# Splitting the input load and the first layer-norm pass into two halves

A Trainium2 kernel in raw Bass, reviewed for correctness before it was run.

## The reference

~~~python
import numpy as np
import jax
import jax.numpy as jnp
def _softmax(x, axis=-1):
    return jax.nn.softmax(x, axis=axis)
def _gelu(x):
    return jax.nn.gelu(x, approximate=True)
def _silu(x):
    return jax.nn.silu(x)
def _sigmoid(x):
    return jax.nn.sigmoid(x)
def _layernorm(x, axis=-1, eps=1e-05):
    m = jnp.mean(x, axis=axis, keepdims=True)
    v = jnp.var(x, axis=axis, keepdims=True)
    return (x - m) / jnp.sqrt(v + eps)
def _scatter_add(tgt, idx, src, axis=0):
    return tgt.at[idx].add(src)
def _segment_sum(src, seg, n):
    return jax.ops.segment_sum(src, seg, n)
kernel_name = 'mk_prb_d1_jaxref_r8_616b84'
def setup_inputs(seed: int=0):
    np.random.seed(seed)
    _w = jnp.asarray
    def _L0_attn_setup():
        import math
        import jax, jax.numpy as jnp
        import numpy as np
        NUM_BUCKETS = 32
        MAX_DISTANCE = 128
        def relative_position_bucket(relative_position, num_buckets=NUM_BUCKETS, max_distance=MAX_DISTANCE):
            num_buckets = num_buckets // 2
            rel_buckets = (relative_position > 0).astype(jnp.int32) * num_buckets
            rp = jnp.abs(relative_position)
            max_exact = num_buckets // 2
            is_small = rp < max_exact
            rp_large = max_exact + (jnp.log(rp.astype(jnp.float32) / max_exact) / math.log(max_distance / max_exact) * (num_buckets - max_exact)).astype(jnp.int32)
            rp_large = jnp.minimum(rp_large, num_buckets - 1)
            return rel_buckets + jnp.where(is_small, rp, rp_large)
        def compute_bias(q_len, k_len, rel_bias_table):
            ctx = jnp.arange(q_len)[:, None]
            mem = jnp.arange(k_len)[None, :]
            buckets = relative_position_bucket(mem - ctx)
            bias = rel_bias_table[buckets]
            return jnp.transpose(bias, (2, 0, 1))[None]
        key = jax.random.key(seed)
        k1, k2, k3, k4 = jax.random.split(key, 4)
        B, N, E, H = (4, 256, 128, 16)
        x = jax.random.normal(k1, (B, N, E), dtype=jnp.float32)
        w_qkv = jax.random.normal(k2, (3 * E, E), dtype=jnp.float32) * E ** (-0.5)
        w_proj = jax.random.normal(k3, (E, E), dtype=jnp.float32) * E ** (-0.5)
        b_proj = jnp.zeros((E,), dtype=jnp.float32)
        rel_bias_table = jax.random.normal(k4, (NUM_BUCKETS, H), dtype=jnp.float32)
        return {'x': x, 'w_qkv': w_qkv, 'w_proj': w_proj, 'b_proj': b_proj, 'rel_bias_table': rel_bias_table}
    _L0_attn_in = _L0_attn_setup()
    def _L0_ffn_setup():
        import jax, jax.numpy as jnp
        import numpy as np
        D = 128
        LW = 16
        DEPTH = 8
        NN = 2 ** DEPTH - 1
        NL = 2 ** DEPTH
        B, S = (2, 128)
        def _fff(x, nw, nb, w1, b1, w2, b2, act):
            node = jnp.zeros(x.shape[:2], dtype=jnp.int32)
            for _ in range(DEPTH):
                logit = jnp.einsum('bsd,bsd->bs', x, nw[node]) + nb[node]
                node = 2 * node + 1 + (logit > 0).astype(jnp.int32)
            leaf = node - NN
            h = act(jnp.einsum('bsd,bsdl->bsl', x, w1[leaf]) + b1[leaf])
            return jnp.einsum('bsl,bsld->bsd', h, w2[leaf]) + b2[leaf]
        def _forward(x, q_nw, q_nb, q_w1, q_b1, q_w2, q_b2, k_nw, k_nb, k_w1, k_b1, k_w2, k_b2, v_nw, v_nb, v_w1, v_b1, v_w2, v_b2, f_nw, f_nb, f_w1, f_b1, f_w2, f_b2):
            mu = jnp.mean(x, -1, keepdims=True)
            sd = jnp.std(x, -1, ddof=1, keepdims=True)
            xn = (x - mu) / jnp.sqrt(sd + 1e-05)
            relu = jax.nn.relu
            q = _fff(xn, q_nw, q_nb, q_w1, q_b1, q_w2, q_b2, relu)
            k = _fff(xn, k_nw, k_nb, k_w1, k_b1, k_w2, k_b2, relu)
            v = _fff(xn, v_nw, v_nb, v_w1, v_b1, v_w2, v_b2, relu)
            att = jax.nn.softmax(jnp.einsum('bqd,bkd->bqk', q, k) / jnp.sqrt(jnp.float32(D)), axis=-1)
            y = xn + jnp.einsum('bqk,bkd->bqd', att, v)
            gelu = lambda t: jax.nn.gelu(t, approximate=False)
            return y + _fff(y, f_nw, f_nb, f_w1, f_b1, f_w2, f_b2, gelu)
        def _make_fff_params(key, scale_in, scale_leaf):
            ks = jax.random.split(key, 4)
            nw = jax.random.normal(ks[0], (NN, D), jnp.float32) * scale_in
            nb = jnp.zeros((NN,), jnp.float32)
            w1 = jax.random.normal(ks[1], (NL, D, LW), jnp.float32) * scale_in
            b1 = jax.random.normal(ks[2], (NL, LW), jnp.float32) * 0.01
            w2 = jax.random.normal(ks[3], (NL, LW, D), jnp.float32) * scale_leaf
            b2 = jnp.zeros((NL, D), jnp.float32)
            return (nw, nb, w1, b1, w2, b2)
        key = jax.random.key(seed)
        kx, kq, kk, kv, kf = jax.random.split(key, 5)
        s_in = 1.0 / np.sqrt(D)
        s_lf = 1.0 / np.sqrt(LW)
        inp = {'x': jax.random.normal(kx, (B, S, D), jnp.float32)}
        for name, kk_ in (('q', kq), ('k', kk), ('v', kv), ('f', kf)):
            nw, nb, w1, b1, w2, b2 = _make_fff_params(kk_, s_in, s_lf)
            inp.update({f'{name}_nw': nw, f'{name}_nb': nb, f'{name}_w1': w1, f'{name}_b1': b1, f'{name}_w2': w2, f'{name}_b2': b2})
        return inp
    _L0_ffn_in = _L0_ffn_setup()
    _d = {'L0_attn_x': _L0_attn_in['x'], 'L0_attn_w_qkv': _L0_attn_in['w_qkv'], 'L0_attn_w_proj': _L0_attn_in['w_proj'], 'L0_attn_b_proj': _L0_attn_in['b_proj'], 'L0_attn_rel_bias_table': _L0_attn_in['rel_bias_table'], 'L0_ffn_q_nw': _L0_ffn_in['q_nw'], 'L0_ffn_q_nb': _L0_ffn_in['q_nb'], 'L0_ffn_q_w1': _L0_ffn_in['q_w1'], 'L0_ffn_q_b1': _L0_ffn_in['q_b1'], 'L0_ffn_q_w2': _L0_ffn_in['q_w2'], 'L0_ffn_q_b2': _L0_ffn_in['q_b2'], 'L0_ffn_k_nw': _L0_ffn_in['k_nw'], 'L0_ffn_k_nb': _L0_ffn_in['k_nb'], 'L0_ffn_k_w1': _L0_ffn_in['k_w1'], 'L0_ffn_k_b1': _L0_ffn_in['k_b1'], 'L0_ffn_k_w2': _L0_ffn_in['k_w2'], 'L0_ffn_k_b2': _L0_ffn_in['k_b2'], 'L0_ffn_v_nw': _L0_ffn_in['v_nw'], 'L0_ffn_v_nb': _L0_ffn_in['v_nb'], 'L0_ffn_v_w1': _L0_ffn_in['v_w1'], 'L0_ffn_v_b1': _L0_ffn_in['v_b1'], 'L0_ffn_v_w2': _L0_ffn_in['v_w2'], 'L0_ffn_v_b2': _L0_ffn_in['v_b2'], 'L0_ffn_f_nw': _L0_ffn_in['f_nw'], 'L0_ffn_f_nb': _L0_ffn_in['f_nb'], 'L0_ffn_f_w1': _L0_ffn_in['f_w1'], 'L0_ffn_f_b1': _L0_ffn_in['f_b1'], 'L0_ffn_f_w2': _L0_ffn_in['f_w2'], 'L0_ffn_f_b2': _L0_ffn_in['f_b2']}
    _x0 = _d['L0_attn_x']
    _d['L0_attn_x'] = jax.random.normal(jax.random.fold_in(jax.random.key(seed), 1), (4, 512, 128), dtype=_x0.dtype)
    del _x0
    return _d
def reference(L0_attn_x, L0_attn_w_qkv, L0_attn_w_proj, L0_attn_b_proj, L0_attn_rel_bias_table, L0_ffn_q_nw, L0_ffn_q_nb, L0_ffn_q_w1, L0_ffn_q_b1, L0_ffn_q_w2, L0_ffn_q_b2, L0_ffn_k_nw, L0_ffn_k_nb, L0_ffn_k_w1, L0_ffn_k_b1, L0_ffn_k_w2, L0_ffn_k_b2, L0_ffn_v_nw, L0_ffn_v_nb, L0_ffn_v_w1, L0_ffn_v_b1, L0_ffn_v_w2, L0_ffn_v_b2, L0_ffn_f_nw, L0_ffn_f_nb, L0_ffn_f_w1, L0_ffn_f_b1, L0_ffn_f_w2, L0_ffn_f_b2):
    def _L0_attn_ref(x, w_qkv, w_proj, b_proj, rel_bias_table):
        import math
        import jax, jax.numpy as jnp
        import numpy as np
        NUM_BUCKETS = 32
        MAX_DISTANCE = 128
        def relative_position_bucket(relative_position, num_buckets=NUM_BUCKETS, max_distance=MAX_DISTANCE):
            num_buckets = num_buckets // 2
            rel_buckets = (relative_position > 0).astype(jnp.int32) * num_buckets
            rp = jnp.abs(relative_position)
            max_exact = num_buckets // 2
            is_small = rp < max_exact
            rp_large = max_exact + (jnp.log(rp.astype(jnp.float32) / max_exact) / math.log(max_distance / max_exact) * (num_buckets - max_exact)).astype(jnp.int32)
            rp_large = jnp.minimum(rp_large, num_buckets - 1)
            return rel_buckets + jnp.where(is_small, rp, rp_large)
        def compute_bias(q_len, k_len, rel_bias_table):
            ctx = jnp.arange(q_len)[:, None]
            mem = jnp.arange(k_len)[None, :]
            buckets = relative_position_bucket(mem - ctx)
            bias = rel_bias_table[buckets]
            return jnp.transpose(bias, (2, 0, 1))[None]
        B, N, C = x.shape
        H = rel_bias_table.shape[1]
        D = C // H
        scale = D ** (-0.5)
        qkv = x @ w_qkv.T
        qkv = qkv.reshape(B, N, 3, H, D)
        q, k, v = (jnp.transpose(qkv, (2, 0, 3, 1, 4))[i] for i in range(3))
        scores = jnp.einsum('bhqd,bhkd->bhqk', q, k) * scale
        scores = scores + compute_bias(N, N, rel_bias_table)
        attn = jax.nn.softmax(scores, axis=-1)
        out = jnp.einsum('bhqk,bhkd->bhqd', attn, v)
        out = jnp.transpose(out, (0, 2, 1, 3)).reshape(B, N, C)
        out = out @ w_proj.T + b_proj
        return out
    def _L0_ffn_ref(x, q_nw, q_nb, q_w1, q_b1, q_w2, q_b2, k_nw, k_nb, k_w1, k_b1, k_w2, k_b2, v_nw, v_nb, v_w1, v_b1, v_w2, v_b2, f_nw, f_nb, f_w1, f_b1, f_w2, f_b2):
        import jax, jax.numpy as jnp
        import numpy as np
        D = 128
        LW = 16
        DEPTH = 8
        NN = 2 ** DEPTH - 1
        NL = 2 ** DEPTH
        B, S = (2, 128)
        def _fff(x, nw, nb, w1, b1, w2, b2, act):
            node = jnp.zeros(x.shape[:2], dtype=jnp.int32)
            for _ in range(DEPTH):
                logit = jnp.einsum('bsd,bsd->bs', x, nw[node]) + nb[node]
                node = 2 * node + 1 + (logit > 0).astype(jnp.int32)
            leaf = node - NN
            h = act(jnp.einsum('bsd,bsdl->bsl', x, w1[leaf]) + b1[leaf])
            return jnp.einsum('bsl,bsld->bsd', h, w2[leaf]) + b2[leaf]
        def _forward(x, q_nw, q_nb, q_w1, q_b1, q_w2, q_b2, k_nw, k_nb, k_w1, k_b1, k_w2, k_b2, v_nw, v_nb, v_w1, v_b1, v_w2, v_b2, f_nw, f_nb, f_w1, f_b1, f_w2, f_b2):
            mu = jnp.mean(x, -1, keepdims=True)
            sd = jnp.std(x, -1, ddof=1, keepdims=True)
            xn = (x - mu) / jnp.sqrt(sd + 1e-05)
            relu = jax.nn.relu
            q = _fff(xn, q_nw, q_nb, q_w1, q_b1, q_w2, q_b2, relu)
            k = _fff(xn, k_nw, k_nb, k_w1, k_b1, k_w2, k_b2, relu)
            v = _fff(xn, v_nw, v_nb, v_w1, v_b1, v_w2, v_b2, relu)
            att = jax.nn.softmax(jnp.einsum('bqd,bkd->bqk', q, k) / jnp.sqrt(jnp.float32(D)), axis=-1)
            y = xn + jnp.einsum('bqk,bkd->bqd', att, v)
            gelu = lambda t: jax.nn.gelu(t, approximate=False)
            return y + _fff(y, f_nw, f_nb, f_w1, f_b1, f_w2, f_b2, gelu)
        def _make_fff_params(key, scale_in, scale_leaf):
            ks = jax.random.split(key, 4)
            nw = jax.random.normal(ks[0], (NN, D), jnp.float32) * scale_in
            nb = jnp.zeros((NN,), jnp.float32)
            w1 = jax.random.normal(ks[1], (NL, D, LW), jnp.float32) * scale_in
            b1 = jax.random.normal(ks[2], (NL, LW), jnp.float32) * 0.01
            w2 = jax.random.normal(ks[3], (NL, LW, D), jnp.float32) * scale_leaf
            b2 = jnp.zeros((NL, D), jnp.float32)
            return (nw, nb, w1, b1, w2, b2)
        return _forward(x, q_nw, q_nb, q_w1, q_b1, q_w2, q_b2, k_nw, k_nb, k_w1, k_b1, k_w2, k_b2, v_nw, v_nb, v_w1, v_b1, v_w2, v_b2, f_nw, f_nb, f_w1, f_b1, f_w2, f_b2)
    x = L0_attn_x
    xn = _layernorm(x, axis=-1)
    x = x + _L0_attn_ref(xn, L0_attn_w_qkv, L0_attn_w_proj, L0_attn_b_proj, L0_attn_rel_bias_table) + _L0_ffn_ref(xn, L0_ffn_q_nw, L0_ffn_q_nb, L0_ffn_q_w1, L0_ffn_q_b1, L0_ffn_q_w2, L0_ffn_q_b2, L0_ffn_k_nw, L0_ffn_k_nb, L0_ffn_k_w1, L0_ffn_k_b1, L0_ffn_k_w2, L0_ffn_k_b2, L0_ffn_v_nw, L0_ffn_v_nb, L0_ffn_v_w1, L0_ffn_v_b1, L0_ffn_v_w2, L0_ffn_v_b2, L0_ffn_f_nw, L0_ffn_f_nb, L0_ffn_f_w1, L0_ffn_f_b1, L0_ffn_f_w2, L0_ffn_f_b2)
    return x
_drawn_inputs = setup_inputs
def setup_inputs(seed=0):
    import zlib
    import numpy as np
    out = dict(_drawn_inputs(seed))
    spreads = {'L0_attn_b_proj': (0.0, 0.1),
     'L0_ffn_q_nb': (0.0, 0.1),
     'L0_ffn_q_b2': (0.0, 0.1),
     'L0_ffn_k_nb': (0.0, 0.1),
     'L0_ffn_k_b2': (0.0, 0.1),
     'L0_ffn_v_nb': (0.0, 0.1),
     'L0_ffn_v_b2': (0.0, 0.1),
     'L0_ffn_f_nb': (0.0, 0.1),
     'L0_ffn_f_b2': (0.0, 0.1)}
    factors = {'L0_ffn_q_b1': 8.0, 'L0_ffn_k_b1': 8.0, 'L0_ffn_v_b1': 6.972, 'L0_ffn_f_b1': 8.0}
    for name, (base, spread) in spreads.items():
        noise = np.random.default_rng([zlib.crc32(name.encode()), seed]).standard_normal(out[name].shape)
        drawn = base * np.exp(spread * noise) if base else spread * noise
        out[name] = jnp.asarray(drawn.astype(out[name].dtype))
    for name, factor in factors.items():
        out[name] = (out[name] * factor).astype(out[name].dtype)
    return out
~~~

## The kernel before

This version passed the check below.

Parts that the change does not touch are left out, as marked.

~~~python
from contextlib import ExitStack
import concourse.bass as bass
from concourse import mybir
F32 = mybir.dt.float32
F32R = mybir.dt.float32r
BF16 = mybir.dt.bfloat16
I32 = mybir.dt.int32
ALU = mybir.AluOpType
ACT = mybir.ActivationFunctionType
X = mybir.AxisListType.X
P = 128
NB, NS = 4, 512
KT = NS // P
NT = NB * KT
H, D = 16, 8
HG = 4
HR = P // HG
NG = H // HG
BUCKETS = 32
SAT = 92
WIN = P + 2 * SAT
STRIP = 2 * NS - P
LEAVES, LW, NODES = 256, 16, 256
LB = P // LW
BLK = LEAVES // LB
TILES = NT + BLK
GT = 4
LOGIT_BANKS = ((2, 3), (4, 5))
PATH_BANKS = (6, 7)
CELL = LEAVES // 8 + 1
CHUNKS = 4
GROUPS = TILES // GT
NTREE = 3
TF = 3
ROW = P + 1
WROW = 2 * P + 1
U = HG * KT
LAG = 4
SLOTS = U + LAG
EARLY = 2
WEIGH_AT = 6
EPS_LN, EPS_SD = 1e-5, 1e-5
LOWEST = -3.0e38
C_ID, C_LQ, C_LK, C_HEAD, C_ONE, C_LEAF, C_B8, C_T, C_REV, C_N = 0, 128, 129, 130, 134, 138, 139, 171, 172, 300
CREDIT = {"ks": 1, "km": 1, "max": 2, "acc": 1, "osb": 1, "pv": 8, "p2": 17, "ot": 1, "pr": 1, "at": 1, "ex": 2,
          "yl": 1, "hr": 1, "hh": 1, "hm": 1, "mk": 1, "yy": 1, "st": 16}
STEPS = NB * NG
STAGE_AT = {"x": 0, "h": 2, "m": 3, "y": 5}
EVERY = 4
TREES_FROM, QK_FROM, ATT_FROM, ROUTE_FROM, F_FROM = -16, 131, 139, 174, 222
ATT_PE, ATT_DVE, ATT_ACT = {"s": 0, "p": 2, "o": 3}, {"s": 0, "o": 3}, {"s": 1, "p": 2}
# ... lines 52 to 71 left out
def build(nc, x, wq, wk, wv, wp, bp, table, onehot, cf, cb, nw, nb, wl, b2, out):
    bias_hi = nc.dram_tensor("bias_hi", [H, 2 * NS], F32).ap()
    bias_lo = nc.dram_tensor("bias_lo", [H, 2 * NS], F32).ap()
    bias_bf = nc.dram_tensor("bias_bf", [H, 2 * NS], BF16).ap()
    xs = [nc.dram_tensor(f"xs{t}", [TILES * P, ROW], F32).ap() for t in range(2)]
    ys = [nc.dram_tensor(f"ys{t}", [TILES * P, P], F32).ap() for t in range(NTREE)]
    ctx = ExitStack()
    with ctx:
        def sb(name, shape, dt=F32):
            return ctx.enter_context(nc.sbuf_tensor(name, shape, dt))
        xnT = sb("xnT", [P, NB * NS])
        u_hi = sb("u_hi", [P, H, WIN], F32R)
        u_lo = sb("u_lo", [P, H, WIN], F32R)
        strip = sb("strip", [P, H, STRIP], BF16)
        qs = sb("qs", [P, 2, NS], F32R)
        km = sb("km", [P, 2, HG, NS], F32R)
        ks = sb("ks", [P, NS])
        pt = sb("pt", [P, 2, HG, NS])
        osb = sb("osb", [P, NS])
        v_all = sb("v_all", [P, NT, P])
        v_aug = sb("v_aug", [P, 2, KT, HG, HR])
        b_pT = sb("b_pT", [P, NS])
        mx = sb("mx", [P, KT, P])
        att = sb("att", [P, KT, P])
        attT = sb("attT", [P, NS])
        pop = sb("pop", [P, 2])
        nbT = sb("nbT", [P, NTREE + 1, 2])
        acc = sb("acc", [P, NT, P])
        wq_s = sb("wq_s", [P, NG, P])
        wk_s = sb("wk_s", [P, NG, P])
        wv_s = sb("wv_s", [P, P])
        wp_s = sb("wp_s", [P, P])
        rc = sb("rc", [P, KT, HG])
        far = sb("far", [P, 2, H])
        cst = sb("cst", [P, C_N])
        rev_r = sb("rev_r", [P, P], F32R)
        cbt = sb("cbt", [P, 2, P], BF16)
        rowm = sb("rowm", [P, HR])
        lkc = sb("lkc", [P, 1])
        fc = sb("fc", [P, 2, H])
        fb = sb("fb", [P, 3, H], BF16)
        kl = sb("kl", [P, NG, P], BF16)
        kr = sb("kr", [P, NS], BF16)
        hmask = sb("hmask", [P, HG])
        left = sb("left", [P, KT, KT - 1])
        xr = sb("xr", [P, NT, ROW])
        yt = sb("yt", [P, NTREE, NT, P])
        xl = sb("xl", [P, 2, GT, ROW])
        wt = sb("wt", [P, 2, GT, WROW])
        xTs = sb("xTs", [P, GT, P])
        hr = sb("hr", [P, GT, P])
        hm = sb("hm", [P, GT, P])
        yl = sb("yl", [P, GT, P])
        slot = sb("slot", [P, NTREE + 1, NT], I32)
        leaf = sb("leaf", [P, NTREE + 1, NT], I32)
        ew = sb("ew", [P, (NTREE + 1) * TILES], I32)
        st = sb("st", [P, 8, NT])
        whole = sb("whole", [P, BLK], I32)
        part_of = sb("part_of", [P, NTREE + 1, NT], I32)
        ewc = sb("ewc", [P, NTREE + 1], I32)
        sm = sb("sm", [P, 5, BLK])
        flat = lambda a: a.rearrange("p a b -> p (a b)")
        t1, t2, t3 = flat(pt[:, 0]), flat(pt[:, 1]), flat(yt[:, 0])
        xn2T = flat(yt[:, 1])
        nodes = flat(v_all[:])
        path_bf = b_pT[:].bitcast(BF16)
        paths = path_bf[:, 0:2 * LEAVES].rearrange("p (h l) -> p h l", h=2)
        blks = path_bf[:, 2 * LEAVES:2 * LEAVES + 2 * (BLK + 2)].rearrange("p (h l) -> p h l", h=2)
        bitsT = flat(yt[:, 2]).bitcast(BF16).rearrange("p (h t) -> p h t", h=2)
        leafT = flat(yt[:, 0]).bitcast(BF16).rearrange("p (h t) -> p h t", h=2)
        nw_f, nb_f = flat(xTs[:])[:, 0:NODES], flat(xTs[:])[:, NODES:2 * NODES]
        yT, bits_f, work_f = flat(yt[:, 0]), flat(yt[:, 1]), flat(yt[:, 2])
        tok = lambda a: a.rearrange("p (t c) -> p t c", c=P)
        f_hi = km[0:H, 0, 0:2].rearrange("p a b -> p (a b)")
        f_lo = km[0:H, 0, 2:4].rearrange("p a b -> p (a b)")
        f_bf = attT[0:H, :].bitcast(BF16)
        bpb = att[:, 0, :]
        tab_s = osb[0:BUCKETS, 0:H]
        nb_rows = osb[0:2 * (NTREE + 1), P:2 * P]
        qT = [flat(t[:]) for t in (xTs, hr, hm, yl)]
        kT = wt[:].rearrange("p a b c -> p (a b c)")
        b_ex = [xl[:].rearrange("p a b c -> p (a b c)")[:, i * NS:(i + 1) * NS] for i in range(2)]
        ps = ctx.enter_context(nc.psum_tensor("ps", [P, 8, NS], F32))
        OB, WB = 4, 6
        BB = {"x": 5, "h": 5, "m": 7, "y": 7}
        FB = (BB["x"], BB["m"])
        VB = (2, 3, 4, 5)
        XB = (4, 5, 0, 1)
        PJ = (1, 0)
        pj = lambda n, which: PATH_BANKS[which] if n == 0 else PJ[which]
        bank = lambda i: ps[:, i, :]
        S = {n: ctx.enter_context(nc.semaphore(n)) for n in (
            "d_ew0 d_ew1 d_ew2 d_ew3 d_x d_c d_w d_u d_b d_f d_z d_n d_sc tc pa oh hb pop nbt d_nb z_mx pl tab_in d_far aug lkc mxc "
            "sl tick rt_in rt_out ones ln_m ln_r ln_sub ln_sq ln_out xT_ps xT_sb xnT_sb tab_ps tab_sb v_ps v_sb lg bit oh5 rk rt id wsc "
            "proj p1 mt p2 pv ot at pr h ex osb ats vr qs ks km max qs2 rc norm acc "
            "lx0 lx1 lw0 lw1 st xT xTs hh hr mk hm yy yl d_nf yT_ps yT_sb "
            "g_y g_v0 g_v1 g_v2 g_v3 g_b g_o0 g_o1 g_o2 g_o3 t_ps t_sb s_ps s_mx s_ex pT_ps pT_sb o_ps y_sb y_add dv d_out").split()}
        LX, LW_ = (S["lx0"], S["lx1"]), (S["lw0"], S["lw1"])
        block = ctx.enter_context(nc.Block())
        @block.sync
        def _(sp):
            for n, k in CREDIT.items():
                sp.sem_inc(S[n], k)
            sp.dma_start(acc[:], x.rearrange("b (t p) c -> p (b t) c", p=P)).then_inc(S["d_x"], 16)
            sp.dma_start(cst[:], cf).then_inc(S["d_c"], 16)
            sp.dma_start(cbt[:], cb).then_inc(S["d_c"], 16)
            for i, t in enumerate((xTs, hr)):
                sp.dma_start(flat(t[0:BUCKETS]), onehot[:, i * NS:(i + 1) * NS]).then_inc(S["d_f"], 16)
            sp.dma_start(tab_s, table).then_inc(S["d_f"], 16)
            sp.dma_start(nb_rows, bass.AP(tensor=nb.tensor, offset=0, ap=[[P, 2 * (NTREE + 1)], [1, P]])).then_inc(S["d_nb"], 16)
            for i, bucket in enumerate((BUCKETS // 2 - 1, BUCKETS - 1)):
                sp.dma_start(far[:, i, :], bass.AP(tensor=table.tensor, offset=bucket * H, ap=[[0, P], [1, H]])
                             ).then_inc(S["d_far"], 16)
            sp.dma_start(bpb, bass.AP(tensor=bp.tensor, offset=0, ap=[[0, P], [1, P]])).then_inc(S["d_w"], 16)
            for dst, src in ((wv_s, wv), (wp_s, wp), (wq_s, wq), (wk_s, wk)):
                sp.dma_start(dst[:], src).then_inc(S["d_w"], 16)
            sp.dma_start(nodes[:, 0:NTREE * NODES].rearrange("p (a n) -> p a n", n=NODES), nw[:, 0:NTREE, :]).then_inc(S["d_n"], 16)
            sp.wait_ge(S["z_mx"], 1)
            n = 3
            zeros = flat(mx[:])[:, 0:n * ROW].unsqueeze(1).to_broadcast([P, TILES // n, n * ROW])
            for t in range(2):
                sp.dma_start(xs[t].rearrange("(p a r) c -> p a (r c)", p=P, r=n),
                             zeros).then_inc(S["d_z"], 16)
            sp.wait_ge(S["tab_sb"], 3)
            sp.dma_start(bias_hi, f_hi.bitcast(F32)).then_inc(S["d_b"], 16)
            sp.dma_start(bias_lo, f_lo.bitcast(F32)).then_inc(S["d_b"], 16)
            sp.dma_start(bias_bf, f_bf).then_inc(S["d_b"], 16)
            sp.wait_ge(S["d_b"], 48)
            for dst, tab in ((u_hi, bias_hi), (u_lo, bias_lo)):
                sp.dma_start(dst[:].bitcast(F32), bass.AP(tensor=tab.tensor, offset=NS - P - SAT,
                                                          ap=[[1, P], [2 * NS, H], [1, WIN]])).then_inc(S["d_u"], 16)
            sp.dma_start(strip[:], bass.AP(tensor=bias_bf.tensor, offset=0,
                                           ap=[[1, P], [2 * NS, H], [1, STRIP]])).then_inc(S["d_u"], 16)
            def rows(n):
                t, m = divmod(n, GROUPS)
                sp.dma_start(xl[:, n % 2], xs[t % 2][m * GT * P:(m + 1) * GT * P, :].rearrange("(t p) c -> p t c", p=P)
                             ).then_inc(LX[n % 2], 16)
            def blocks(n):
                return [sp.value_load(ew[0:1, n * GT + k:n * GT + k + 1], min_val=0, max_val=4 * BLK - 1) for k in range(GT)]
            def weights(block_of, par):
                for k, e in enumerate(block_of):
                    sp.dma_start(wt[:, par, k, :], wl[bass.ds(e, 1), :, :].rearrange("a p c -> p (a c)")).then_inc(LW_[par], 16)
            def turn(n, last):
                if n + 2 < last:
                    t = (n + 2) // GROUPS
                    if (n + 2) % GROUPS == 0:
                        sp.wait_ge(S[f"d_ew{t}"], 16)
                        sp.wait_ge(S["d_sc"], 16 * NT * (t + 1))
                    sp.wait_ge(S["mk"], n + 1 + CREDIT["mk"])
                    rows(n + 2)
                    block_of = blocks(n + 2)
                    sp.wait_ge(S["yy"], n + 1 + CREDIT["yy"])
                    weights(block_of, n % 2)
                t, m = divmod(n, GROUPS)
                sp.wait_ge(S["yl"], n + 1 + CREDIT["yl"])
                sp.dma_start(ys[t % NTREE][m * GT * P:(m + 1) * GT * P, :].rearrange("(t p) c -> p t c", p=P), yl[:]
                             ).then_inc(S["st"], 16)
            sp.wait_ge(S["d_ew0"], 16)
            sp.wait_ge(S["d_sc"], 16 * NT)
            for n in range(2):
                rows(n)
                weights(blocks(n), n)
            for n in range(NTREE * GROUPS):
                turn(n, NTREE * GROUPS)
            sp.wait_ge(S["s_ex"], KT)
            sp.dma_start(nw_f, nw[:, TF, :]).then_inc(S["d_nf"], 16)
            sp.dma_start(nb_f, bass.AP(tensor=nb.tensor, offset=TF * NODES, ap=[[0, P], [1, NODES]])
                         ).then_inc(S["d_nf"], 16)
            sp.wait_ge(S["id"], TF + 1)
            sp.dma_start(ew[0:1, TF * TILES:(TF + 1) * TILES], ewc[0:TILES, TF:TF + 1]).then_inc(S["d_ew3"], 16)
            sp.wait_ge(S["d_ew3"], 16)
            sp.wait_ge(S["y_sb"], NT)
            for n in range(NTREE * GROUPS, NTREE * GROUPS + 2):
                weights(blocks(n), n % 2)
            sp.wait_ge(S["d_sc"], 16 * NT * (TF + 1))
            for n in range(NTREE * GROUPS, NTREE * GROUPS + 2):
                rows(n)
            for n in range(NTREE * GROUPS, (NTREE + 1) * GROUPS):
                turn(n, (NTREE + 1) * GROUPS)
            for b in range(NB):
                sp.wait_ge(S["y_add"], b + 1)
                sp.wait_ge(S["acc"], b + 1 + CREDIT["acc"])
                sp.dma_start(out[b].rearrange("(t p) c -> p t c", p=P), acc[:, b * KT:(b + 1) * KT, :]).then_inc(S["d_out"], 16)
            sp.wait_ge(S["d_out"], 16 * NB)
        @block.gpsimd
        def _(pool):
            pool.memset(flat(mx[:]), 0.0).then_inc(S["z_mx"], 1)
            pool.memset(xr[:, :, P:ROW], 0.0).then_inc(S["ones"], 1)
            pool.memset(v_aug[:].rearrange("p a b c d -> p (a b c d)"), 1.0).then_inc(S["ones"], 1)
            done = [0]
            def settle(ins):
                done[0] += 1
                ins.then_inc(S["pl"], 1)
                pool.wait_ge(S["pl"], done[0])
            G = nc.gpsimd
            def far_rows():
                settle(G.tensor_tensor(fc[:, 0], far[:, 1, :], far[:, 0, :], ALU.subtract))
                settle(G.tensor_copy(fb[:, 0], fc[:, 0]))
                settle(G.tensor_tensor(fc[:, 1], fc[:, 0], fb[:, 0], ALU.subtract))
# ... lines 271 to 290 left out
                cells = flat(kl[:]).rearrange("p (h r) -> p h r", r=HR)[:, :, 25:31].rearrange("p h (two k) -> p h two k", two=2)
                settle(G.tensor_tensor(cells, fc[:, 0].unsqueeze(2).unsqueeze(2).to_broadcast([P, H, 2, 3]),
                                       rowm[:, 0:3].unsqueeze(1).unsqueeze(1).to_broadcast([P, H, 2, 3]), ALU.mult))
                settle(G.tensor_copy(tok(kr[:])[:, 1:KT], rowm[:, 0:3].unsqueeze(2).to_broadcast([P, 3, P])))
                settle(G.memset(flat(kl[96:97]).rearrange("p (h r) -> p h r", r=HR)[:, :, 24:25], 1.0))
                settle(G.memset(kr[96:97, :], 1.0))
# ... lines 297 to 325 left out
                pool.sem_inc(S["tc"], 1)
            def left_rows():
                settle(G.memset(left[:].rearrange("p a b -> p (a b)"), -1.0))
                settle(G.affine_select(left[:], left[:], [[-P, KT], [P, KT - 1]], ALU.is_ge, 0.0,
                                       base=P - SAT - 1, channel_multiplier=-1))
                pool.wait_ge(S["d_z"], 32)
                for k in range(2 * HG):
                    c = HR * (k // 2) + 25 + 3 * (k % 2)
                    G.tensor_copy(mx[:, :, c:c + 3], left[:]).then_inc(S["mxc"], 1)
            def scatter(t):
                pool.wait_ge(S["sl"], t + 1)
                if t >= 2:
                    pool.wait_ge(S["mk"], GROUPS * (t - 1) + CREDIT["mk"])
                settle(G.tensor_copy(xr[:, :, P], part_of[:, t, :]))
                for k in range(NT):
                    pool.indirect_dma_start(out=xs[t % 2][:, :], out_offset=bass.IndirectOffsetOnAxis(ap=slot[:, t, k:k + 1], axis=0),
                                            in_=xr[:, k, :], in_offset=None).then_inc(S["d_sc"], 16)
                pool.wait_ge(S["d_sc"], 16 * NT * (t + 1))
            def fetch(dst, src, idx, op, done):
                pool.indirect_dma_start(out=dst, out_offset=None, in_=src[:, :],
                                        in_offset=bass.IndirectOffsetOnAxis(ap=idx, axis=0), compute_op=op).then_inc(done, 16)
            def gather_b2(t):
                for k in range(NT):
                    fetch(yt[:, t, k, :], b2, leaf[:, t, k:k + 1], ALU.bypass, S["g_b"])
            def gather(t):
                pool.wait_ge(S["g_b"], 16 * NT * (t + 1))
                pool.wait_ge(S["st"], 16 * GROUPS * (t + 1) + CREDIT["st"])
                for k in range(NT):
                    fetch(yt[:, t, k, :], ys[t], slot[:, t, k:k + 1], ALU.add, S["g_y"] if t < 2 else S[f"g_v{k // KT}"])
                if t < 2:
                    pool.wait_ge(S["g_y"], 16 * NT * (t + 1))
            tree_edges()
            pool.wait_ge(S["d_far"], 32)
            pool.wait_ge(S["d_f"], 48)
            G.tensor_tensor(tab_s, tab_s, far[0:BUCKETS, 0, :], ALU.subtract).then_inc(S["tab_in"], 1)
            tree_rows()
            far_rows()
            pool.wait_ge(S["d_w"], 16 * 5)
            pool.wait_ge(S["ln_sub"], 1)
            pool.wait_ge(S["ln_sq"], 1)
            nc.gpsimd.tensor_tensor(acc[:], acc[:], bpb.unsqueeze(1).to_broadcast([P, NT, P]), ALU.add).then_inc(S["wsc"], 1)
            left_rows()
            scatter(0)
            scatter(1)
            pool.wait_ge(S["id"], NTREE)
            gather_b2(0)
            gather_b2(1)
            scatter(2)
            gather_b2(2)
            for t in range(NTREE):
                gather(t)
            scatter(TF)
            for k in range(NT):
                fetch(xr[:, k, 0:P], b2, leaf[:, TF, k:k + 1], ALU.add, S["g_b"])
            pool.wait_ge(S["g_b"], 16 * NT * (TF + 1))
            pool.wait_ge(S["st"], 16 * GROUPS * (NTREE + 1) + CREDIT["st"])
            for k in range(NT):
                fetch(xr[:, k, 0:P], ys[0], slot[:, TF, k:k + 1], ALU.add, S[f"g_o{k // KT}"])
            for b in range(NB):
                pool.wait_ge(S[f"g_o{b}"], 16 * KT)
                if b < NB - 1:
                    pool.wait_ge(S["acc"], b + 1 + CREDIT["acc"])
                part = slice(b * KT, (b + 1) * KT)
                G.tensor_tensor(acc[:, part], acc[:, part], xr[:, part, 0:P], ALU.add).then_inc(S["y_add"], 1)
        @block.vector
        def _(dve):
            V = nc.vector
            count = [0]
            def then(ins):
                count[0] += 1
                ins.then_inc(S["dv"], 1)
                dve.wait_ge(S["dv"], count[0])
            col = lambda c, n=1: cst[:, c:c + n]
            lg_bank = lambda k: bank(k).rearrange("p (t n) -> p t n", n=NODES)
            HT = NT // 2
            rev = ps[0:H, WB:WB + 2, :]
            two = lambda a: a.rearrange("p (a b) -> p a b", a=2)
            def table_high():
                dve.wait_ge(S["tab_ps"], 1)
                V.tensor_copy(two(f_hi), rev).then_inc(S["tab_sb"], 1)
            def table_low():
                dve.wait_ge(S["tab_sb"], 1)
                V.tensor_tensor(two(f_lo), rev, two(f_hi).bitcast(F32), ALU.subtract).then_inc(S["tab_sb"], 1)
                V.tensor_copy(two(f_bf), rev).then_inc(S["tab_sb"], 1)
            def inverse_root(k, nth):
                v, r, e = st[:, k, :], st[:, 6, :], st[:, 7, :]
                dve.wait_ge(S["rt_in"], nth)
                dve.wait_ge(S["rt_out"], nth)
                then(V.reciprocal(r, st[:, 5, :]))
                then(V.tensor_tensor(e, r, r, ALU.mult))
                then(V.tensor_tensor(e, e, v, ALU.mult))
                then(V.tensor_scalar(e, e, -0.5, 1.5, ALU.mult, ALU.add))
                then(V.tensor_tensor(v, r, e, ALU.mult))
            halves = (slice(0, HT), slice(HT, NT))
            wide = lambda k, part: st[:, k, part].unsqueeze(2).to_broadcast([P, HT, P])
            dve.wait_ge(S["d_x"], 16)
            for half in halves:
                then(V.tensor_reduce(st[:, 0, half], acc[:, half, :], X, ALU.add))
                then(V.tensor_scalar(st[:, 0, half], st[:, 0, half], -1.0 / P, None, ALU.mult))
                dve.sem_inc(S["ln_m"], 1)
            V.tensor_tensor(tok(t1), acc[:], st[:, 0, :].unsqueeze(2).to_broadcast([P, NT, P]), ALU.add).then_inc(S["ln_sub"], 1)
            table_high()
            dve.wait_ge(S["nbt"], 1)
            then(V.tensor_scalar(nbT[:].rearrange("p t h -> p (t h)"), ps[:, 5, 0:2 * (NTREE + 1)], -1.0, None,
                                 ALU.mult))
            dve.sem_inc(S["nbt"], 1)
            dve.wait_ge(S["ln_sq"], 1)
            V.tensor_scalar(st[:, 4, :], st[:, 1, :], 1.0 / P, EPS_LN, ALU.mult, ALU.add).then_inc(S["rt_in"], 1)
            inverse_root(4, 1)
            dve.sem_inc(S["ln_r"], 1)
            dve.wait_ge(S["ln_sub"], 1)
            V.tensor_tensor(tok(t1)[:, 0:HT], tok(t1)[:, 0:HT], wide(4, halves[0]), ALU.mult).then_inc(S["ln_out"], 1)
            then(V.tensor_tensor(st[:, 1, :], st[:, 1, :], st[:, 4, :], ALU.mult))
            then(V.tensor_tensor(st[:, 1, :], st[:, 1, :], st[:, 4, :], ALU.mult))
            dve.wait_ge(S["ln_out"], 1)
            then(V.tensor_reduce(st[:, 2, halves[0]], tok(t1)[:, 0:HT], X, ALU.add))
            dve.wait_ge(S["ln_out"], 2)
            then(V.tensor_tensor(st[:, 3, :], st[:, 2, :], st[:, 2, :], ALU.mult))
            then(V.scalar_tensor_tensor(st[:, 3, :], st[:, 3, :], -1.0 / P, st[:, 1, :], ALU.mult, ALU.add))
            then(V.tensor_scalar(st[:, 3, :], st[:, 3, :], 1.0 / (P - 1), None, ALU.mult))
            dve.sem_inc(S["rt_in"], 1)
            then(V.tensor_scalar(st[:, 2, :], st[:, 2, :], -1.0 / P, None, ALU.mult))
            dve.wait_ge(S["rt_out"], 2)
            then(V.tensor_scalar(st[:, 6, :], st[:, 5, :], 1e-18, None, ALU.max))
            then(V.reciprocal(st[:, 6, :], st[:, 6, :]))
            then(V.tensor_tensor(st[:, 6, :], st[:, 6, :], st[:, 3, :], ALU.mult))
            then(V.tensor_tensor(st[:, 6, :], st[:, 6, :], st[:, 5, :], ALU.add))
            V.tensor_scalar(st[:, 3, :], st[:, 6, :], 0.5, EPS_SD, ALU.mult, ALU.add).then_inc(S["rt_in"], 1)
            inverse_root(3, 3)
            then(V.tensor_tensor(st[:, 2, :], st[:, 2, :], st[:, 3, :], ALU.mult))
            dve.sem_inc(S["ln_r"], 1)
            V.tensor_tensor(xr[:, 0:HT, 0:P], tok(t1)[:, 0:HT], wide(3, halves[0]), ALU.mult).then_inc(S["ln_sub"], 1)
            dve.wait_ge(S["ln_sub"], 2)
            V.tensor_tensor(xr[:, 0:HT, 0:P], xr[:, 0:HT, 0:P], wide(2, halves[0]), ALU.add).then_inc(S["ln_out"], 1)
            for k in range(4):
                dve.wait_ge(S["xT_ps"], k + 1)
                V.tensor_copy(xnT[:, k * NS:(k + 1) * NS], bank(k)).then_inc(S["xnT_sb"], 1)
            table_low()
            dve.wait_ge(S["d_w"], 16 * 5)
            dve.wait_ge(S["d_c"], 32)
            V.tensor_copy(rev_r[:], col(C_REV, P)).then_inc(S["wsc"], 1)
            V.tensor_scalar(wq_s[:], wq_s[:], float(D) ** -0.5, None, ALU.mult).then_inc(S["wsc"], 1)
            dve.wait_ge(S["ones"], 2)
            def decide(t, nbv, bits, work, where):
                wb = work.bitcast(BF16)
                part = lambda a, n: wb[:, a * NT:(a + n) * NT].rearrange("p (t n) -> p t n", n=n)
                for nth, (k, b_) in enumerate(where):
                    dve.wait_ge(S["lg"], 8 * t + nth + 1)
                    V.tensor_tensor(bits[:, 2 * k:2 * k + 2, :], lg_bank(b_), nbv.unsqueeze(1).to_broadcast([P, 2, NODES]),
                                    ALU.is_gt).then_inc(S["bit"], 1)
                    yield
                dve.wait_ge(S["bit"], 8 * t + 8)
                at, here = 0, None
                for lv in range(5):
                    n = 1 << lv
                    nxt = part(at, 2 * n).rearrange("p t (j two) -> p t j two", two=2)
                    b = bits[:, :, n - 1:2 * n - 1]
                    if lv == 0:
                        V.tensor_scalar(nxt[:, :, :, 0], b, -1.0, 1.0, ALU.mult, ALU.add)
                        then(V.tensor_copy(nxt[:, :, :, 1], b))
                    else:
                        then(V.tensor_tensor(nxt[:, :, :, 1], here, b, ALU.mult))
                        then(V.tensor_tensor(nxt[:, :, :, 0], here, nxt[:, :, :, 1], ALU.subtract))
                    here, at = part(at, 2 * n), at + 2 * n
                    if lv >= 2:
                        yield
                dve.sem_inc(S["oh5"], 1)
                low = bits[:, :, 127:255]
                for n, nm in ((64, 2.0), (32, 4.0)):
                    kids = low.rearrange("p t (j two) -> p t j two", two=2)
                    dif, nxt = part(at, n), part(at + n, n)
                    then(V.tensor_tensor(dif, kids[:, :, :, 1], kids[:, :, :, 0], ALU.subtract))
                    yield
                    then(V.scalar_tensor_tensor(dif, dif, nm, bits[:, :, n - 1:2 * n - 1], ALU.add, ALU.mult))
                    yield
                    then(V.tensor_tensor(nxt, dif, kids[:, :, :, 0], ALU.add))
                    yield
                    low, at = nxt, at + 2 * n
                then(V.tensor_tensor(low, low, col(C_B8, BLK).unsqueeze(1).to_broadcast([P, NT, BLK]), ALU.add))
                then(V.tensor_tensor(low, low, here, ALU.mult))
                yield
                then(V.tensor_reduce(st[:, 4, :], low, X, ALU.add))
                then(V.tensor_scalar(leaf[:, t, :], st[:, 4, :], float(LEAVES * t), None, ALU.add))
                then(V.tensor_scalar(part_of[:, t, :], leaf[:, t, :], LB - 1, None, ALU.bitwise_and))
                yield
            def ranked(t, work, rank):
                here = work.bitcast(BF16)[:, 30 * NT:62 * NT].rearrange("p (t n) -> p t n", n=BLK)
                dve.wait_ge(S["rk"], t + 1)
                c = lambda i, n=BLK: sm[:, i, 0:n]
                then(V.tensor_scalar(whole[:], ps[:, rank[1], 0:BLK], float(P - 1), None, ALU.add))
                then(V.tensor_scalar(whole[:], whole[:], -P, None, ALU.bitwise_and))
                then(V.tensor_copy(c(0), whole[:]))
                yield
                V.memset(c(2), 1.0)
                then(V.memset(c(3), 0.0))
                then(V.tensor_tensor_scan(c(3), c(2), c(0), 0.0, ALU.mult, ALU.add))
                then(V.tensor_tensor(c(1), c(3), c(0), ALU.subtract))
                rows = work[:, 32 * NT:64 * NT].rearrange("p (t n) -> p t n", n=BLK)
                V.tensor_tensor(rows, bank(rank[0]).rearrange("p (t n) -> p t n", n=BLK),
                                c(1).unsqueeze(1).to_broadcast([P, NT, BLK]), ALU.add).then_inc(S["rt"], 1)
                dve.wait_ge(S["rt"], t + 1)
                yield
# ... lines 528 to 560 left out
            for i in range(NTREE * CHUNKS + 3):
# ... lines 562 to 567 left out
                if c == 1 and t > 0:
                    places(t - 1, t1)
                    if t == NTREE:
                        dve.wait_ge(S["d_b"], 48)
# ... lines 572 to 574 left out
                if c == 2 and t > 0:
                    for _ in ranked(t - 1, t1, (0, 1)):
                        pass
            def row_max(n, g, u):
# ... lines 579 to 588 left out
            def normalise(n, b, g):
# ... lines 590 to 595 left out
                a = att[:, :, g * HG * D:(g + 1) * HG * D].rearrange("p t (j d) -> p t j d", d=D)
                V.tensor_tensor(a, o[:, :, :, 0:D], rc[:].unsqueeze(3).to_broadcast([P, KT, HG, D]), ALU.mult
                                ).then_inc(S["norm"], 1)
            def add_out(b):
                dve.wait_ge(S["pr"], b + 1 + CREDIT["pr"])
                if b == NB - 1:
                    dve.wait_ge(S["y_add"], NB)
                a = acc[:, b * KT:(b + 1) * KT, :]
                V.tensor_tensor(a, a, bank(WB).rearrange("p (t c) -> p t c", c=P), ALU.add).then_inc(S["acc"], 1)
            def stage(k, n):
                if k == "m":
# ... lines 607 to 675 left out
        def _(act):
            A = nc.scalar
# ... lines 678 to 680 left out
            for i in range(NT):
                if i % (NT // 2) == 0:
                    act.wait_ge(S["ln_m"], i // (NT // 2) + 1)
                last = A.activation(tok(t2)[:, i], acc[:, i], ACT.Square, bias=st[:, 0, i:i + 1], accum_out=st[:, 1, i:i + 1])
            last.then_inc(S["ln_sq"], 1)
            root(1, 4)
            act.wait_ge(S["ln_r"], 1)
            act.wait_ge(S["ln_sub"], 1)
            for i in range(NT // 2, NT):
                last = A.activation(tok(t1)[:, i], tok(t1)[:, i], ACT.Copy, scale=st[:, 4, i:i + 1], accum_out=st[:, 2, i:i + 1])
            last.then_inc(S["ln_out"], 1)
            root(2, 3)
# ... lines 693 to 695 left out
            for i in range(NT // 2, NT):
                last = A.activation(xr[:, i, 0:P], tok(t1)[:, i], ACT.Identity, scale=st[:, 3, i:i + 1], bias=st[:, 2, i:i + 1])
            last.then_inc(S["ln_out"], 1)
            for k in range(4):
# ... lines 700 to 820 left out
        def _(pe):
            T = nc.tensor
            ident = cst[:, C_ID:C_ID + P]
            quarter = lambda b_, k: ps[:, b_, k * P:(k + 1) * P]
            pe.wait_ge(S["tab_in"], 1)
            for i, t in enumerate((xTs, hr)):
                b_ = WB + i
                last = T.matmul(ps[0:H, b_, :], tab_s, flat(t[0:BUCKETS]), start=True, stop=True)
# ... lines 829 to 832 left out
            T.transpose(ps[:, 5, 0:n], nb_rows, cst[0:n, C_ID:C_ID + n]).then_inc(S["nbt"], 1)
            def transposes(src, banks, halves):
                for k, b_ in enumerate(banks):
                    if k % 2 == 0:
                        pe.wait_ge(S["ln_out"], halves)
                    if halves == 4 and k >= 2:
                        pe.wait_ge(S["xnT_sb"], k - 1)
                    for i in range(4):
                        last = T.transpose(quarter(b_, i), src(4 * k + i), ident)
                    last.then_inc(S["xT_ps"], 1)
            transposes(lambda i: tok(t1)[:, i, :], range(4), 2)
            pe.wait_ge(S["nbt"], 2)
            transposes(lambda i: xr[:, i, 0:P], XB, 4)
# ... lines 846 to 865 left out
            def settled(i):
# ... lines 867 to 870 left out
                for k in range(4 * c, 4 * c + 4):
                    half, n = divmod(k, NT // 2)
                    for h in range(2):
                        last = T.matmul(ps[:, half, n * CELL:(n + 1) * CELL], leafT[:, h, k * P:(k + 1) * P], blks[:, h, 0:CELL],
                                        start=h == 0, stop=h == 1)
                if c == CHUNKS - 1:
                    last.then_inc(S["hb"], 1)
            def ranks(t, work, rank):
# ... lines 879 to 883 left out
                for i in range(NT - 1):
                    T.matmul(ps[:, rank[0], (i + 1) * BLK:], ones, o[:, i:i + 1, :].to_broadcast([P, NT - 1 - i, BLK]),
                             start=False, stop=i == NT - 2)
                for i in range(NT):
# ... lines 888 to 906 left out
            for i in range(NTREE * CHUNKS + 3):
# ... lines 908 to 912 left out
                if c == 2 and t > 0:
                    ranks(t - 1, t1, (0, 1))
                if 1 <= i <= NTREE * CHUNKS:
                    follow(i - 1)
# ... lines 917 to 939 left out
            def scores_k(n, g, u, par):
# ... lines 941 to 946 left out
                T.matmul(bank(2 + u % 2), km[:, par, j, kt * P:(kt + 1) * P], qs[:, par, :], start=True, stop=False)
                for half, stop in ((u_hi, False), (u_lo, True)):
                    last = T.matmul(ps[:, 2 + u % 2, lo:hi], rev_r[:], half[:, HG * g + j, u0:u0 + hi - lo], start=False, stop=stop)
                last.then_inc(S["p2"], 1)
            def weigh(n, kt, par):
# ... lines 952 to 959 left out
            def max_rows(n):
# ... lines 961 to 964 left out
                elif g == 1:
                    pe.wait_ge(S["qs2"], n)
                    pe.wait_ge(S["acc"], b + CREDIT["acc"])
                else:
                    pe.wait_ge(S["norm"], n - 1)
# ... lines 970 to 992 left out
            def stage(k, n, par):
                half = n // 2
                if k == "x":
                    pe.wait_ge(LX[par], half * 16 + 16)
                    pe.wait_ge(S["hr"], n + CREDIT["hr"])
                    for i in range(GT):
                        last = T.transpose(quarter(BB[k], i), xl[:, par, i, 0:P], ident)
                    last.then_inc(S["xT"], 1)
                elif k == "h":
                    pe.wait_ge(LW_[par], half * (16 * GT) + 16 * GT)
                    pe.wait_ge(S["xTs"], n + 1)
                    for i in range(GT):
                        last = T.matmul(quarter(BB[k], i), wt[:, par, i, 0:P], xTs[:, i, :], start=True, stop=True)
                    last.then_inc(S["hh"], 1)
                elif k == "m":
                    pe.wait_ge(S["yl"], n + CREDIT["yl"])
                    for i in range(GT):
                        last = T.transpose(quarter(BB[k], i), xl[:, par, i, P:ROW].to_broadcast([P, P]), ident)
                    last.then_inc(S["mk"], 1)
                else:
# ... lines 1013 to 1149 left out
def kernel(**inp):
# ... lines 1151 to 1168 left out
    b2 = np.zeros((4 * LEAVES, P), np.float32)
    for i, t in enumerate(trees):
        nw[:, i, :NODES - 1] = get(t, "nw").T
        nb[i, :NODES - 1] = get(t, "nb")
# ... lines 1173 to 1183 left out
    args = [nc.dram_tensor(f"in_{k}", v.shape, mybir.dt.from_np(v.dtype), kind="ExternalInput").ap() for k, v in arrays.items()]
    out = nc.dram_tensor("out", (NB, NS, P), F32, kind="ExternalOutput").ap()
# ... lines 1186 to 1189 left out
~~~

## The change

The load of `x` into `acc` becomes two DMAs of eight token tiles each, so the layer-norm statistics can start when the first half has arrived. VectorE waits for `d_x` at 16 and then at 32. For each half it computes the negated mean, signals `ln_m`, and subtracts the mean into `t1`. This overlaps the second half of the load with the reduction, the subtraction and ScalarE's squares of the first half.

~~~diff
--- before.py
+++ after.py
@@ -171,9 +171,11 @@
         @block.sync
         def _(sp):
             for n, k in CREDIT.items():
                 sp.sem_inc(S[n], k)
-            sp.dma_start(acc[:], x.rearrange("b (t p) c -> p (b t) c", p=P)).then_inc(S["d_x"], 16)
+            for half in range(2):
+                part = slice(half * NT // 2, (half + 1) * NT // 2)
+                sp.dma_start(acc[:, part], x.rearrange("b (t p) c -> p (b t) c", p=P)[:, part]).then_inc(S["d_x"], 16)
             sp.dma_start(cst[:], cf).then_inc(S["d_c"], 16)
             sp.dma_start(cbt[:], cb).then_inc(S["d_c"], 16)
             for i, t in enumerate((xTs, hr)):
                 sp.dma_start(flat(t[0:BUCKETS]), onehot[:, i * NS:(i + 1) * NS]).then_inc(S["d_f"], 16)
@@ -417,14 +419,15 @@
                 then(V.tensor_scalar(e, e, -0.5, 1.5, ALU.mult, ALU.add))
                 then(V.tensor_tensor(v, r, e, ALU.mult))
             halves = (slice(0, HT), slice(HT, NT))
             wide = lambda k, part: st[:, k, part].unsqueeze(2).to_broadcast([P, HT, P])
-            dve.wait_ge(S["d_x"], 16)
-            for half in halves:
+            for i, half in enumerate(halves):
+                dve.wait_ge(S["d_x"], 16 * (i + 1))
                 then(V.tensor_reduce(st[:, 0, half], acc[:, half, :], X, ALU.add))
                 then(V.tensor_scalar(st[:, 0, half], st[:, 0, half], -1.0 / P, None, ALU.mult))
                 dve.sem_inc(S["ln_m"], 1)
-            V.tensor_tensor(tok(t1), acc[:], st[:, 0, :].unsqueeze(2).to_broadcast([P, NT, P]), ALU.add).then_inc(S["ln_sub"], 1)
+                diff = V.tensor_tensor(tok(t1)[:, half], acc[:, half], wide(0, half), ALU.add)
+            diff.then_inc(S["ln_sub"], 1)
             table_high()
             dve.wait_ge(S["nbt"], 1)
             then(V.tensor_scalar(nbT[:].rearrange("p t h -> p (t h)"), ps[:, 5, 0:2 * (NTREE + 1)], -1.0, None,
                                  ALU.mult))
~~~

## The check

The check is the build for the chip, then a run in the instruction-level simulator with its race detector on. The run must end, and the outputs must be finite and agree with the reference within bounds. The ways it can end:

A. it passes
B. a data race: two accesses to the same memory (SBUF, PSUM or DRAM) that nothing orders, a PSUM bank conflict among them
C. a semaphore race: a wait that different increments can meet, or an increment or clear that is not ordered with a wait and can change what the wait sees
D. deadlock or hang: instructions wait on each other for ever, whether the build finds the cycle, the simulator stops, or the run times out
E. NaN or inf turns up in an output or on the way
F. wrong values: finite, but they differ from the reference by more than the check allows
G. a read of memory that was never written or still holds another tile's data, or an access out of bounds
H. the build refuses the kernel: no space, an operand or instruction that the hardware rules do not allow, or a check of the builder such as low-precision accumulation
I. the chip stops the program with an error

## The review, before the run

**`acc` and `d_x` (most risk).** SP issues two loads back to back, `acc[:, 0:8]` and `acc[:, 8:16]`. Both end in `.then_inc(S["d_x"], 16)`, and SP does not wait between them. VectorE runs `dve.wait_ge(S["d_x"], 16 * (i + 1))`, that is 16 for the first half and 32 for the second.

The wait for 32 is the sum of all increments, so it is sound. The wait for 16 is made while 32 increments can be in flight.

The Trainium skill's page "DMA: Bandwidth & Descriptors" says a DMA's 16 is made of single increments from engines that finish independently. It adds that two DMAs in flight on one semaphore can satisfy a wait meant for the first, and asks for one semaphore per in-flight slot. Both transfers have 128 partitions as their slowest dimension, so k = 16 for each. Fifteen increments from the first load plus one from the second make 16 while one engine's eight partitions of `acc[:, 0:8]` are still stale. Issue order on SP does not exclude this.

The readers that depend on this wait are `V.tensor_reduce(st[:, 0, half], acc[:, half, :], ...)`, the new subtraction, and ScalarE's `Square` through `ln_m`. ScalarE has no `d_x` wait in the lines shown. Before the change the only increment was one 16, so the same wait was exact.

**Does the rest of the kernel rely on such partial waits?**
- Shared load semaphores are waited at full count where shown: `d_c` at 32, `d_f` at 48, `d_w` at `16 * 5`, `d_b` at 48, `d_far` and `d_z` at 32.
- Slots that overlap get their own names: `lx0/lx1`, `d_ew0..3`, `g_v0..3`, `g_o0..3`.
- `g_b` looks like a counterexample, because `gather(0)` waits for 256 after three groups were issued. However, `scatter(2)` sits between on the same queue and waits for its full `d_sc`. By the same page's strongly ordered semaphore writes, that already covers groups 0 and 1. The last group is waited at its full 768.

So `g_b` does not show that the check accepts two loads on one queue as strictly ordered. It remains possible that the detector treats one issuing queue as first-in first-out, in which case 16 can only mean the first load.

**Checked and found safe.**
- Slices: `half * NT // 2` gives 0, 8 and 16. In DRAM `(b t)` merges, since four tiles of 16384 elements equal one batch stride of 65536. The second half starts at tile 8 on both sides.
- `wide(0, half)` has shape `[P, HT, P]` with HT = 8, matching `acc[:, half]` and `tok(t1)[:, half]`. It is defined before the loop.
- `st[:, 0, half]` is settled by `then` before the subtraction reads it. The subtraction adds nothing to `dv`, so that count is unchanged.
- `ln_sub` still rises by one, now from the second subtraction. The first has no increment, but VectorE completes in order. The kernel already relies on this with `V.memset(c(2), 1.0)` before a counted memset.
- `ln_m` still rises once per half, after the settled mean. ScalarE waits for 1 and then 2.
- GpSimd's in-place add of `bpb` to `acc` waits for `ln_sub` and `ln_sq`. Both follow the wait for 32, so both loads and all earlier readers are finished.
- While the second load is in flight, only tiles 0 to 7 of `acc` are meant to be read, which is disjoint from its target.
- PSUM is untouched by the new lines, and the arithmetic is the same operation on the same values.
- No cycle is added: SP does not wait on VectorE between the loads.

**Least trust:** `dve.wait_ge(S["d_x"], 16 * (i + 1))` at i = 0. No line shown makes the second load's increments come after that wait. Separate semaphores per half would close it.

Chances: A 0.33, B 0.10, C 0.52, D 0.01, E 0.01, F 0.01, G 0.01, H 0.01, I 0.00.

Forecast: C

## The result

The version failed with a semaphore race.

~~~text
SemaphoreRace: DVE (I-3828) waits for semaphore $104 d_x >= 16, which can be met by SP (I-70) (incremented it to 16) and also by SP (I-71) (incremented it to 32): on hardware the wait may pass after either.
~~~

## The repair

A later version passed the same check. Against the failing version:

~~~diff
--- before.py
+++ after.py
@@ -155,32 +155,32 @@
         OB, WB = 4, 6
         BB = {"x": 5, "h": 5, "m": 7, "y": 7}
         FB = (BB["x"], BB["m"])
         VB = (2, 3, 4, 5)
         XB = (4, 5, 0, 1)
         PJ = (1, 0)
         pj = lambda n, which: PATH_BANKS[which] if n == 0 else PJ[which]
         bank = lambda i: ps[:, i, :]
         S = {n: ctx.enter_context(nc.semaphore(n)) for n in (
-            "d_ew0 d_ew1 d_ew2 d_ew3 d_x d_c d_w d_u d_b d_f d_z d_n d_sc tc pa oh hb pop nbt d_nb z_mx pl tab_in d_far aug lkc mxc "
+            "d_ew0 d_ew1 d_ew2 d_ew3 d_x d_x1 d_c d_w d_u d_b d_f d_z d_n d_sc tc pa oh hb pop nbt d_nb z_mx pl tab_in d_far aug lkc mxc "
             "sl tick rt_in rt_out ones ln_m ln_r ln_sub ln_sq ln_out xT_ps xT_sb xnT_sb tab_ps tab_sb v_ps v_sb lg bit oh5 rk rt id wsc "
             "proj p1 mt p2 pv ot at pr h ex osb ats vr qs ks km max qs2 rc norm acc "
             "lx0 lx1 lw0 lw1 st xT xTs hh hr mk hm yy yl d_nf yT_ps yT_sb "
             "g_y g_v0 g_v1 g_v2 g_v3 g_b g_o0 g_o1 g_o2 g_o3 t_ps t_sb s_ps s_mx s_ex pT_ps pT_sb o_ps y_sb y_add dv d_out").split()}
         LX, LW_ = (S["lx0"], S["lx1"]), (S["lw0"], S["lw1"])
         block = ctx.enter_context(nc.Block())
         @block.sync
         def _(sp):
             for n, k in CREDIT.items():
                 sp.sem_inc(S[n], k)
             for half in range(2):
                 part = slice(half * NT // 2, (half + 1) * NT // 2)
-                sp.dma_start(acc[:, part], x.rearrange("b (t p) c -> p (b t) c", p=P)[:, part]).then_inc(S["d_x"], 16)
+                sp.dma_start(acc[:, part], x.rearrange("b (t p) c -> p (b t) c", p=P)[:, part]).then_inc(S[("d_x", "d_x1")[half]], 16)
             sp.dma_start(cst[:], cf).then_inc(S["d_c"], 16)
             sp.dma_start(cbt[:], cb).then_inc(S["d_c"], 16)
             for i, t in enumerate((xTs, hr)):
                 sp.dma_start(flat(t[0:BUCKETS]), onehot[:, i * NS:(i + 1) * NS]).then_inc(S["d_f"], 16)
             sp.dma_start(tab_s, table).then_inc(S["d_f"], 16)
             sp.dma_start(nb_rows, bass.AP(tensor=nb.tensor, offset=0, ap=[[P, 2 * (NTREE + 1)], [1, P]])).then_inc(S["d_nb"], 16)
             for i, bucket in enumerate((BUCKETS // 2 - 1, BUCKETS - 1)):
                 sp.dma_start(far[:, i, :], bass.AP(tensor=table.tensor, offset=bucket * H, ap=[[0, P], [1, H]])
                              ).then_inc(S["d_far"], 16)
@@ -415,19 +415,19 @@
                 dve.wait_ge(S["rt_out"], nth)
                 then(V.reciprocal(r, st[:, 5, :]))
                 then(V.tensor_tensor(e, r, r, ALU.mult))
                 then(V.tensor_tensor(e, e, v, ALU.mult))
                 then(V.tensor_scalar(e, e, -0.5, 1.5, ALU.mult, ALU.add))
                 then(V.tensor_tensor(v, r, e, ALU.mult))
             halves = (slice(0, HT), slice(HT, NT))
             wide = lambda k, part: st[:, k, part].unsqueeze(2).to_broadcast([P, HT, P])
             for i, half in enumerate(halves):
-                dve.wait_ge(S["d_x"], 16 * (i + 1))
+                dve.wait_ge(S[("d_x", "d_x1")[i]], 16)
                 then(V.tensor_reduce(st[:, 0, half], acc[:, half, :], X, ALU.add))
                 then(V.tensor_scalar(st[:, 0, half], st[:, 0, half], -1.0 / P, None, ALU.mult))
                 dve.sem_inc(S["ln_m"], 1)
                 diff = V.tensor_tensor(tok(t1)[:, half], acc[:, half], wide(0, half), ALU.add)
             diff.then_inc(S["ln_sub"], 1)
             table_high()
             dve.wait_ge(S["nbt"], 1)
             then(V.tensor_scalar(nbT[:].rearrange("p t h -> p (t h)"), ps[:, 5, 0:2 * (NTREE + 1)], -1.0, None,
                                  ALU.mult))
~~~

## Which parts matter

Each of these was run through the same check:

- only the part of the repair at lines 164 to 164 (from `"d_ew0 d_ew1 d_ew2 d_ew3 d_x d_c d_w d_u d_b d_f d_z d_n d_sc tc pa oh`) of the failing version: failed with a semaphore race, as before
- the repair without its part at lines 177 to 177 (from `sp.dma_start(acc[:, part], x.rearrange("b (t p) c -> p (b t) c", p=P)[`) of the failing version: failed with a semaphore race, as before
- the repair without its part at lines 424 to 424 (from `dve.wait_ge(S["d_x"], 16 * (i + 1))`) of the failing version: deadlocked ("DeadlockException: Deadlock detected! / simulate(): machine quiescent with 52 timeline(s) still parked — deadlock: /   core 0 I-3194: parked on SemWait { wait: SyncWait { sync_type: semaphore, id: 135, ant_name: Some("ln_sub"), wait_mode: sem_ge_imm, wait_value: Some(1), wait_reg: None }, receive_overhead_ns: 8 }")

## Why

**The fault.** Before the change, one DMA filled all of `acc` and was the only increment of `d_x`. A wait for 16 could therefore mean only that this DMA had finished.

The change makes two DMAs in `for half in range(2):`. Both end in `.then_inc(S["d_x"], 16)`, and SP waits for nothing between them. VectorE then runs `dve.wait_ge(S["d_x"], 16 * (i + 1))`, which asks for 16 at i = 0 and 32 at i = 1.

The total is 32, so the second wait is met only when both loads have contributed in full. The first wait is different: it asks for 16 while up to 32 can be on the way. No line makes SP hold the second load back until VectorE has passed that wait.

The tool reports this: the wait `d_x >= 16` "can be met by SP (I-70) (incremented it to 16) and also by SP (I-71) (incremented it to 32)". The values 16 and 32 mark I-70 as the first half's load and I-71 as the second's in the order simulated. I-3828 is VectorE's wait at i = 0, since the shown code asks for 16 on `d_x` only there. The wait is meant to prove that `acc[:, 0:8]` has arrived, and it does not.

**The repair.** Three lines change:

- the name list gains `d_x1`;
- the load increments `S[("d_x", "d_x1")[half]]`;
- VectorE waits for 16 on `S[("d_x", "d_x1")[i]]`.

Each semaphore then has a single DMA behind it, so 16 can come only from the load whose data is read next. This is a cure, not a silencing. It gives each in-flight load its own semaphore, as the Trainium skill's page "DMA: Bandwidth & Descriptors" asks. It also keeps the split and the overlap.

**What the partial runs show.**

- Adding only the name fails as before, because nothing uses it.
- Leaving out the load line fails with the same race: both loads still raise `d_x`, and the first wait is still for 16 on it. That version would also leave the wait on `d_x1` without an increment, but the race is what was reported.
- Leaving out the wait line deadlocks. In VectorE's code order, the wait at i = 1 comes before `diff.then_inc(S["ln_sub"], 1)`. It asks for 32 on `d_x`, which now receives only 16, so `ln_sub` is never raised. The instruction parked on `ln_sub >= 1` waits for VectorE, and VectorE waits for an increment that no longer exists.

The load line and the wait line must therefore change together. The name is needed for either to build, though the repair without it was not run. The other changed lines, namely the slices, `wide(0, half)` and the move of the `ln_sub` increment, stand unchanged in the passing version and needed no repair.

**Not settled.** The deadlock message does not name the engine parked on `ln_sub`. GpSimd's wait fits, since ScalarE's shown wait on `ln_sub` comes after a wait for `ln_m` at 2, which would also be unmet. No run shows how much time the split saves.

## On a chip

It could do harm on a chip: by the Trainium skill's page "DMA: Bandwidth & Descriptors", the 16 of a load is the sum of separate engine completions, so 15 from the first load and one from the second can pass the wait while one engine's partitions of `acc[:, 0:8]` are still stale. The mean and the subtraction could then use stale values, and nothing in the lines shown would notice. This rests on that page and the code; no chip run is shown.

## The review in hindsight

The review was right, and the deciding step was to compare the first wait with everything that could be in flight: "The wait for 16 is made while 32 increments can be in flight." It separated this from the wait for 32, which it called sound because it is "the sum of all increments". The tool's message objects to the wait for 16.

It also worked the failure out as fifteen increments from one load and one from the other, and named the repair that later passed: "Separate semaphores per half would close it."

The one real weakness is the 0.33 left on A, resting on the possibility that "the detector treats one issuing queue as first-in first-out". The DMA page the review had already cited says completion is not FIFO per issuing engine. The kernel's own habit of separate names for overlapping loads, `lx0/lx1` and `g_v0..3`, which the review listed, pointed the same way. Both supported a firmer forecast.

## What to carry to other kernels

When one DMA is split into several so that work can start early, check every wait on its semaphore again. A wait for less than the sum of all increments in flight does not say which DMA has finished, even when one engine issued them in order. Give each piece that is waited for separately its own semaphore, and change the increment and the wait together: here, changing only the increment turned the race into a deadlock.
